# A change to a kernel

A Trainium2 kernel in Tile for eight cores. Each change is traced through the code before it is run; then its result is given, and at the end why.

## The inputs

From the reference program:

~~~python
kernel_name = 'mk_prb_d1_jaxref_r8_142960'
~~~

The reference program's inputs, by name, type and shape, before any split over the cores:

~~~text
L0_attn_x: bfloat16 [8, 1024, 128]
L0_attn_qkv_w: bfloat16 [128, 384]
L0_attn_qkv_b: bfloat16 [384]
L0_attn_gate_w: bfloat16 [128, 128]
L0_attn_gate_b: bfloat16 [128]
L0_attn_ln_g: bfloat16 [128]
L0_attn_ln_b: bfloat16 [128]
L0_ffn_router_w: bfloat16 [8, 128]
L0_ffn_router_b: bfloat16 [8]
L0_ffn_temperature: bfloat16 [1]
L0_ffn_wg: bfloat16 [8, 128, 256]
L0_ffn_wp: bfloat16 [8, 128, 256]
L0_ffn_wo: bfloat16 [8, 256, 128]
~~~

## The kernel

This version passes the check below.

~~~python
import math
from concourse import mybir
from concourse.libnrt import PhysicalAddress, get_dma_mask_from_physical, logical_to_physical_core_id
F32 = mybir.dt.float32
BF16 = mybir.dt.bfloat16
AF = mybir.ActivationFunctionType
ALU = mybir.AluOpType
AX = mybir.AxisListType
LN_EPS = 1e-5
DEN_EPS = 1e-6
GATE_EPS = 1e-8
def _core(arm, rank):
    logical = arm.logical - arm.logical % 8 + rank
    return PhysicalAddress.from_phys(logical_to_physical_core_id(logical, arm.node_id_4), node_id=arm.node_id_4)
def input_shard_spec():
    return {"L0_attn_x": (("core_a", "core_b", "hbm"), None, None)}
def kernel(tc, ins, outs):
    nc = tc.nc
    x_d = ins["L0_attn_x"]
    out = outs[0]
    T, D, E, FF, J = 1024, 128, 8, 256, 8
    with tc.sbuf_pool(name="const", bufs=1) as cp, tc.sbuf_pool(name="work", bufs=2) as wp, \
            tc.sbuf_pool(name="small", bufs=1) as sp, \
            tc.psum_pool(name="psm", bufs=6) as psm, tc.psum_pool(name="pso", bufs=1) as pso:
        def med(name, shape, dt=F32):
            return psm.tile(shape, dt, tag="m", name=name)
        def rtr(name, shape, dt=F32):
            return pso.tile(shape, dt, tag="o1", name=name)
        x_nat = cp.tile([128, J, D], BF16, name="x_nat")
        xs_src = x_d[0].rearrange("(c p i) d -> p c (i d)", p=128, i=2)
        xv = x_nat[:].rearrange("p (c i) d -> p c (i d)", i=2)
        vec = cp.tile([32, 128], BF16, name="vec")
        rbt = cp.tile([128, 16], BF16, name="rbt")
        wqkv = cp.tile([128, 512], BF16, name="wqkv")
        vec2 = cp.tile([32, 128], BF16, name="vec2")
        row = cp.tile([1, 256], BF16, name="row")
        qb = ins["L0_attn_qkv_b"]
        vlg = cp.tile([1, 128], BF16, name="vlg")
        wg = cp.tile([128, E, FF], BF16, name="wg")
        wgs = ins["L0_ffn_wg"].rearrange("e d f -> d e f")
        nc.sync.dma_start(out=xv[:, 0:2, :], in_=xs_src[:, 0:2, :])
        nc.sync.dma_start(out=vec[0:8, :], in_=ins["L0_ffn_router_w"][:, :])
        nc.sync.dma_start(out=xv[:, 2:4, :], in_=xs_src[:, 2:4, :])
        nc.sync.dma_start(out=rbt[:, 8:9], in_=ins["L0_ffn_temperature"][:].unsqueeze(0).to_broadcast([128, 1]))
        nc.sync.dma_start(out=vlg[:, :], in_=ins["L0_attn_ln_g"][:].unsqueeze(0))
        nc.sync.dma_start(out=wqkv[:, 0:384], in_=ins["L0_attn_qkv_w"][:, :])
        nc.sync.dma_start(out=wqkv[:, 384:512], in_=ins["L0_attn_gate_w"][:, :])
        nc.sync.dma_start(out=rbt[:, 0:8], in_=ins["L0_ffn_router_b"][:].unsqueeze(0).to_broadcast([128, 8]))
        nc.sync.dma_start(out=vec2[0:1, :], in_=ins["L0_attn_ln_b"][:].unsqueeze(0))
        nc.sync.dma_start(out=vec2[1:2, :], in_=ins["L0_attn_gate_b"][:].unsqueeze(0))
        nc.sync.dma_start(out=vec2[2:5, :], in_=qb.rearrange("(a d) -> a d", a=3))
        nc.sync.dma_start(out=row[0:1, :], in_=qb[128:384].unsqueeze(0))
        wpj = cp.tile([128, E, FF], BF16, name="wpj")
        wo = cp.tile([128, E, 2, D], BF16, name="wo")
        wps = ins["L0_ffn_wp"].rearrange("e d f -> d e f")
        wos = ins["L0_ffn_wo"].rearrange("e (c p) d -> p e c d", p=128)
        for dst, src in ((wg, wgs), (wpj, wps), (wo, wos)):
            for h in range(2):
                s = slice(4 * h, 4 * h + 4)
                nc.sync.dma_start(out=dst[:, s], in_=src[:, s])
        def smt(name, shape, dt=F32):
            return sp.tile(shape, dt, name=name)
        identf = cp.tile([128, 128], F32, name="identf")
        ident = cp.tile([128, 128], BF16, name="ident")
        warm = cp.tile([128, 512], BF16, name="warm")
        mask = cp.tile([128, 2, 2, 128], BF16, name="mask")
        ones = cp.tile([128, 512], BF16, name="ones")
        onesf = cp.tile([128, 128], F32, name="onesf")
        onesd = cp.tile([128, 128], BF16, name="onesd")
        vaug = cp.tile([128, J, D + 1], BF16, name="vaug")
        cst = cp.tile([128, 4], F32, name="cst")
        dmy = cp.tile([128, 1], F32, name="dmy")
        V, A, G, PE = nc.vector, nc.scalar, nc.gpsimd, nc.tensor
        H = [slice(0, 512), slice(512, 1024)]
        brow = smt("brow", [128, 256], BF16)
        def bj(a):
            return a.unsqueeze(2).to_broadcast([128, J, E])
        def be(a):
            return a.unsqueeze(1).to_broadcast([128, J, E])
        ET = mybir.EngineType
        order = tc.manual_schedule(engines={ET.PE, ET.Activation, ET.DVE, ET.Pool})
        order.__enter__()
        V.memset(ident[:], 1.0)
        G.affine_select(out=ident[:], in_=ident[:], compare_op=ALU.is_equal, fill=0.0, base=0,
                        pattern=[[-1, 128]], channel_multiplier=1)
        V.memset(warm[:], 0.0)
        V.memset(cst[:, 0:1], LN_EPS)
        V.memset(cst[:, 1:2], LN_EPS * LN_EPS)
        V.memset(cst[:, 2:3], math.log(2.0))
        A.activation(out=dmy[:], in_=cst[:, 0:1], func=AF.Sqrt)
        warm_ps = pso.tile([128, 512], F32, tag="o1", name="warm_ps")
        for _ in range(4):
            PE.matmul(out=warm_ps[:], lhsT=warm[:, 0:128], rhs=warm[:], start=True, stop=True)
        V.memset(onesd[:], 1.0 / D)
        V.memset(onesf[:], 1.0)
        V.memset(vaug[:, :, D:D + 1], 1.0)
        V.memset(ones[:], 1.0)
        G.memset(brow[:], 0.0)
        V.tensor_copy(out=identf[:], in_=ident[:])
        G.memset(mask[:], 1.0)
        G.affine_select(out=mask[:], in_=mask[:], compare_op=ALU.is_ge, fill=0.0, base=0,
                        pattern=[[0, 2], [0, 2], [1, 128]], channel_multiplier=-1)
        G.affine_select(out=mask[:, 1, 0, :], in_=mask[:, 1, 0, :], compare_op=ALU.is_ge, fill=0.0, base=-1,
                        pattern=[[1, 128]], channel_multiplier=-1)
        st = smt("st", [128, J, 6])
        xrT = cp.tile([128, J, 128], BF16, name="xrT")
        pv = rtr("pv", [128, 8], BF16)
        PE.transpose(out=pv[:], in_=vec[0:8, :], identity=ident[0:8, 0:8])
        mu, var, dm = smt("mu", [128, J]), smt("var", [128, J]), smt("dm", [128, J])
        rwT, itemp, wc = smt("rwT", [128, 8], BF16), smt("itemp", [128, 1]), smt("wc", [128, 8])
        w3, bT = smt("w3", [128, 24], BF16), smt("bT", [128, 8])
        raw_ps = {}
        def raw_t(h):
            pt = med("pt", [128, 4, 128], BF16)
            for jj in range(4):
                PE.transpose(out=pt[:, jj, :], in_=x_nat[:, 4 * h + jj, :], identity=ident[:])
            raw_ps[h] = pt
        def raw_t_copy(h):
            A.copy(out=xrT[:, 4 * h:4 * h + 4, :], in_=raw_ps[h][:])
        def bn(j):
            V.bn_stats(out=st[:, j, :], in_=x_nat[:, j, :])
        def warmup(n):
            wt = med("warm_t", [128, 512])
            for _ in range(n):
                PE.matmul(out=wt[:], lhsT=warm[:, 0:128], rhs=warm[:], start=True, stop=True)
        sqs, rstd, s2, ms2 = smt("sqs", [128, 2, J]), smt("rstd", [128, J]), smt("s2", [128, J]), smt("ms2", [128, J])
        xn2 = cp.tile([128, J, D], BF16, name="xn2")
        xnT = cp.tile([128, T], BF16, name="xnT")
        lngc, cols, lnb = smt("lngc", [128, 1]), smt("cols", [128, 8]), smt("lnb", [128, 1], BF16)
        wqs, pws = smt("wqs", [128, 512], BF16), smt("pws", [128, 8])
        HJ = [slice(0, 4), slice(4, 8)]
        def var1(h):
            V.tensor_tensor(out=dm[:, HJ[h]], in0=st[:, HJ[h], 1], in1=st[:, HJ[h], 4], op=ALU.subtract)
            V.tensor_tensor(out=var[:, HJ[h]], in0=st[:, HJ[h], 2], in1=st[:, HJ[h], 5], op=ALU.add)
        def var2(h):
            V.scalar_tensor_tensor(out=dm[:, HJ[h]], in0=dm[:, HJ[h]], scalar=0.25, in1=dm[:, HJ[h]],
                                   op0=ALU.mult, op1=ALU.mult)
        def var3(h):
            V.scalar_tensor_tensor(out=var[:, HJ[h]], in0=var[:, HJ[h]], scalar=1.0 / D, in1=dm[:, HJ[h]],
                                   op0=ALU.mult, op1=ALU.add)
        def sqrt2(h):
            A.activation(out=sqs[:, 1, HJ[h]], in_=var[:, HJ[h]], func=AF.Sqrt, bias=cst[:, 1:2], scale=1.0 + LN_EPS)
        def s2_step(h):
            V.reciprocal(out=s2[:, HJ[h]], in_=sqs[:, 1, HJ[h]])
        def mu_step(h):
            G.tensor_tensor(out=mu[:, HJ[h]], in0=st[:, HJ[h], 1], in1=st[:, HJ[h], 4], op=ALU.add)
        def ms2_step(h):
            V.scalar_tensor_tensor(out=ms2[:, HJ[h]], in0=mu[:, HJ[h]], scalar=-0.5, in1=s2[:, HJ[h]],
                                   op0=ALU.mult, op1=ALU.mult)
        def xn2_step(eng, j):
            eng.tensor_scalar(out=xn2[:, j, :], in0=x_nat[:, j, :], scalar1=s2[:, j:j + 1],
                              scalar2=ms2[:, j:j + 1], op0=ALU.mult, op1=ALU.add)
        def mm_xnT(h):
            pt = med("pt", [128, 512], BF16)
            for jj in range(4):
                PE.transpose(out=pt[:, jj * 128:(jj + 1) * 128], in_=xn2[:, 4 * h + jj, :], identity=ident[:])
            return pt
        bcol = smt("bcol", [128, 4])
        qT = cp.tile([128, T], BF16, name="qT")
        kT = cp.tile([128, T], BF16, name="kT")
        th = cp.tile([128, T], F32, name="th")
        kk = cp.tile([128, T], F32, name="kk")
        ek = cp.tile([128, T], F32, name="ek")
        eqx = cp.tile([128, T], F32, name="eqx")
        qpos = cp.tile([128, 512], F32, name="qpos")
        pgs, pks, pqs, pvs = {}, {}, {}, {}
        def mm_gate(h):
            pgs[h] = med("pg", [128, 512])
            PE.matmul(out=pgs[h][:], lhsT=wqs[:, 384:512], rhs=xnT[:, H[h]], start=True, stop=True)
        def mm_k(h):
            pks[h] = med("pk", [128, 512])
            PE.matmul(out=pks[h][:], lhsT=wqs[:, 128:256], rhs=xnT[:, H[h]], start=True, stop=False)
            PE.matmul(out=pks[h][:], lhsT=brow[:, 0:128], rhs=ones[:], start=False, stop=True)
        def mm_q(h):
            pqs[h] = pso.tile([128, 512], F32, tag="o0", name="pq1") if h else med("pq", [128, 512])
            PE.matmul(out=pqs[h][:], lhsT=wqs[:, 0:128], rhs=xnT[:, H[h]], start=True, stop=True)
        def mm_v(h):
            pvs[h] = med("pvv", [128, 4, 128])
            for jj in range(4):
                j = 4 * h + jj
                o = pvs[h][:, jj, :]
                PE.matmul(out=o, lhsT=xnT[:, j * 128:(j + 1) * 128], rhs=wqs[:, 256:384],
                          start=(jj == 0), stop=False, skip_group_check=True)
                PE.matmul(out=o, lhsT=ones[:, 0:128], rhs=brow[:, 128:256], start=False, stop=(jj == 3),
                          skip_group_check=True)
        def a_tanh(h):
            A.activation(out=th[:, H[h]], in_=pgs[h][:], func=AF.Tanh, scale=0.5, bias=bcol[:, 2:3])
        def v_kk(h):
            V.scalar_tensor_tensor(out=kk[:, H[h]], in0=th[:, H[h]], scalar=1.0, in1=pks[h][:],
                                   op0=ALU.add, op1=ALU.mult)
        def g_mk(h):
            G.tensor_scalar(out=ek[:, H[h]], in0=kk[:, H[h]], scalar1=0.0, scalar2=None, op0=ALU.min)
            G.tensor_scalar(out=kk[:, H[h]], in0=kk[:, H[h]], scalar1=0.0, scalar2=None, op0=ALU.max)
        def a_rk(h):
            A.activation(out=ek[:, H[h]], in_=kk[:, H[h]], func=AF.Relu, scale=-0.5)
        def a_ek(h):
            A.activation(out=ek[:, H[h]], in_=ek[:, H[h]], func=AF.Exp, scale=0.5 if h == 0 else -1.0,
                         bias=cst[:, 2:3])
        def v_kT(h):
            V.scalar_tensor_tensor(out=kT[:, H[h]], in0=kk[:, H[h]], scalar=2.0, in1=ek[:, H[h]],
                                   op0=ALU.add, op1=ALU.max)
        def g_pk(h):
            G.tensor_scalar(out=kk[:, H[h]], in0=kk[:, H[h]], scalar1=0.0, scalar2=None, op0=ALU.max)
        def g_kT(h):
            G.tensor_tensor(out=kT[:, H[h]], in0=kk[:, H[h]], in1=ek[:, H[h]], op=ALU.add)
        def a_rq(h):
            A.activation(out=eqx[:, H[h]], in_=pqs[h][:], func=AF.Relu, scale=-1.0, bias=bcol[:, 0:1])
        def a_eq(h):
            A.activation(out=eqx[:, H[h]], in_=eqx[:, H[h]], func=AF.Exp, scale=-1.0)
        def a_pq(h):
            A.activation(out=qpos[:], in_=pqs[h][:], func=AF.Relu, bias=bcol[:, 3:4])
        def g_qT(h):
            G.tensor_tensor(out=qT[:, H[h]], in0=qpos[:], in1=eqx[:, H[h]], op=ALU.add)
        def v_qT(h):
            V.scalar_tensor_tensor(out=qT[:, H[h]], in0=pqs[h][:], scalar=bcol[:, 1:2], in1=eqx[:, H[h]],
                                   op0=ALU.add, op1=ALU.max)
        def a_v(h):
            A.copy(out=vaug[:, 4 * h:4 * h + 4, 0:D], in_=pvs[h][:])
        rg = cp.tile([128, 2, E, 2, 512], BF16, name="rg")
        pgm = {}
        def mm_g(b, k):
            pgm[b, k] = med("pgm", [128, 512])
            PE.matmul(out=pgm[b, k][:], lhsT=wg[:, k // 2, (k % 2) * 128:(k % 2 + 1) * 128],
                      rhs=xnT[:, H[b]], start=True, stop=True)
        def a_g(b, k):
            A.activation(out=rg[:, b, k // 2, k % 2, :], in_=pgm[b, k][:], func=AF.Relu)
        gq = [(b, k) for b in range(2) for k in range(2 * E)]
        gpos = [0, 0]
        def gm(n):
            for _ in range(n):
                if gpos[0] < len(gq):
                    mm_g(*gq[gpos[0]])
                    gpos[0] += 1
        def ga(n):
            for _ in range(n):
                if gpos[1] < gpos[0]:
                    a_g(*gq[gpos[1]])
                    gpos[1] += 1
        def pje(a):
            return a.rearrange("p j e -> p (j e)")
        def pej(a):
            return a.rearrange("p j e -> p e j")
        raw_t(0)
        A.copy(out=rwT[:], in_=pv[:])
        pw = rtr("pw", [128, 8])
        PE.matmul(out=pw[:], lhsT=onesd[:], rhs=rwT[:], start=True, stop=True)
        A.copy(out=pws[:], in_=pw[:])
        raw_t_copy(0)
        raw_t(1)
        warmup(3)
        for j in range(4):
            bn(j)
        var1(0)
        bn(4)
        var2(0)
        mu_step(0)
        bn(5)
        var3(0)
        sqrt2(0)
        raw_t_copy(1)
        G.tensor_tensor(out=wc[:], in0=rwT[:], in1=pws[:], op=ALU.subtract)
        G.tensor_copy(out=w3[:, 0:8], in_=wc[:])
        G.tensor_tensor(out=wc[:], in0=wc[:], in1=w3[:, 0:8], op=ALU.subtract)
        G.tensor_copy(out=w3[:, 8:16], in_=wc[:])
        G.tensor_tensor(out=w3[:, 16:24], in0=wc[:], in1=w3[:, 8:16], op=ALU.subtract)
        V.tensor_scalar(out=itemp[:], in0=rbt[:, 8:9], scalar1=0.1, scalar2=None, op0=ALU.max)
        bn(6)
        V.reciprocal(out=itemp[:], in_=itemp[:])
        bn(7)
        s2_step(0)
        var1(1)
        ms2_step(0)
        var2(1)
        mu_step(1)
        var3(1)
        xn2_step(V, 1)
        xn2_step(G, 2)
        A.activation(out=xn2[:, 0, :], in_=x_nat[:, 0, :], func=AF.Identity, scale=s2[:, 0:1], bias=ms2[:, 0:1])
        sqrt2(1)
        A.activation(out=sqs[:, 0, :], in_=var[:], func=AF.Sqrt, bias=cst[:, 0:1])
        xn2_step(V, 3)
        pr = pso.tile([128, J, 24], F32, tag="o0", name="pr")
        for j in range(J):
            PE.matmul(out=pr[:, j, :], lhsT=xrT[:, j, :], rhs=w3[:], start=(j == 0), stop=(j == J - 1),
                      skip_group_check=True)
        warmup(3)
        plg = med("plg", [128, 1], BF16)
        PE.transpose(out=plg[:], in_=vlg[0:1, :], identity=ident[0:1, 0:1])
        G.tensor_scalar(out=bT[:], in0=rbt[:, 0:8], scalar1=itemp[:], scalar2=None, op0=ALU.mult)
        A.activation(out=dmy[:], in_=sqs[:, 1, 0:1], func=AF.Exp, scale=0.0)
        px0 = mm_xnT(0)
        prs, sc, rm = smt("prs", [128, J, E]), smt("sc", [128, J, E]), smt("rm", [128, J])
        rsT = smt("rsT", [128, J])
        V.tensor_reduce(out=prs[:], in_=pr[:].rearrange("p j (s e) -> p j e s", s=3), axis=AX.X, op=ALU.add)
        s2_step(1)
        V.reciprocal(out=rstd[:], in_=sqs[:, 0, :])
        ms2_step(1)
        V.tensor_scalar(out=rsT[:], in0=rstd[:], scalar1=itemp[:], scalar2=None, op0=ALU.mult)
        for j in (6, 7):
            xn2_step(G, j)
        V.tensor_tensor(out=sc[:], in0=prs[:], in1=bj(rsT[:]), op=ALU.mult)
        pb = med("pb", [128, 8], BF16)
        PE.transpose(out=pb[:, 0:5], in_=vec2[0:5, :], identity=ident[0:5, 0:5])
        V.tensor_copy(out=lnb[:], in_=pb[:, 0:1])
        V.tensor_copy(out=cols[:, 0:5], in_=pb[:, 0:5])
        pbias = med("pbias", [128, 2])
        PE.matmul(out=pbias[:, 0:1], lhsT=wqkv[:, 0:128], rhs=lnb[:], start=True, stop=False, skip_group_check=True)
        PE.matmul(out=pbias[:, 1:2], lhsT=wqkv[:, 384:512], rhs=lnb[:], start=False, stop=True, skip_group_check=True)
        pbr = pso.tile([1, 256], F32, tag="o0", name="pbr")
        PE.matmul(out=pbr[:], lhsT=lnb[:], rhs=wqkv[:, 128:384], start=True, stop=False)
        PE.matmul(out=pbr[:], lhsT=ones[0:1, 0:1], rhs=row[0:1, :], start=False, stop=True)
        A.copy(out=brow[0:1, :], in_=pbr[:])
        V.tensor_tensor(out=sc[:], in0=sc[:], in1=be(bT[:]), op=ALU.add)
        V.tensor_copy(out=xnT[:, H[0]], in_=px0[:])
        V.tensor_reduce(out=rm[:], in_=sc[:], axis=AX.X, op=ALU.max)
        V.tensor_copy(out=lngc[:], in_=plg[:])
        xn2_step(V, 4)
        warmup(1)
        V.tensor_tensor(out=sc[:], in0=sc[:], in1=bj(rm[:]), op=ALU.subtract)
        xn2_step(V, 5)
        V.tensor_scalar(out=wqs[:], in0=wqkv[:], scalar1=lngc[:], scalar2=None, op0=ALU.mult)
        gm(2)
        pst = rtr("pst", [64, 128])
        PE.transpose(out=pst[:], in_=pje(sc[:]), identity=identf[:])
        px1 = mm_xnT(1)
        mm_gate(0)
        Ex = smt("Ex", [128, J, E])
        m64, cm = smt("m64", [64, 1]), smt("cm", [128, E])
        ga(1)
        A.activation(out=Ex[:], in_=sc[:], func=AF.Exp)
        A.copy(out=xnT[:, H[1]], in_=px1[:])
        V.tensor_reduce(out=m64[:], in_=pst[:], axis=AX.X, op=ALU.max)
        V.tensor_tensor(out=bcol[:, 2:3], in0=pbias[:, 1:2], in1=cols[:, 1:2], op=ALU.add)
        V.tensor_scalar(out=bcol[:, 2:3], in0=bcol[:, 2:3], scalar1=0.5, scalar2=None, op0=ALU.mult)
        V.scalar_tensor_tensor(out=bcol[:, 0:1], in0=pbias[:, 0:1], scalar=-1.0, in1=cols[:, 2:3],
                               op0=ALU.mult, op1=ALU.subtract)
        qf, mr, rs1 = smt("qf", [128, J]), smt("mr", [128, J]), smt("rs1", [128, J])
        base = cp.tile([128, J, D], F32, name="base")
        G.tensor_tensor(out=qf[:], in0=rstd[:], in1=rstd[:], op=ALU.mult)
        G.tensor_tensor(out=mr[:], in0=mu[:], in1=rstd[:], op=ALU.mult)
        G.tensor_scalar(out=rs1[:], in0=rstd[:], scalar1=1.0, scalar2=None, op0=ALU.add)
        G.tensor_tensor(out=qf[:], in0=qf[:], in1=var[:], op=ALU.mult)
        G.tensor_scalar(out=mr[:], in0=mr[:], scalar1=-0.5, scalar2=None, op0=ALU.mult)
        G.tensor_scalar(out=qf[:], in0=qf[:], scalar1=LN_EPS, scalar2=None, op0=ALU.add)
        def g_base0(js):
            for j in js:
                G.tensor_scalar(out=base[:, j, :], in0=x_nat[:, j, :], scalar1=rs1[:, j:j + 1],
                                scalar2=mr[:, j:j + 1], op0=ALU.mult, op1=ALU.add)
        r, rsum, c = smt("r", [128, J]), smt("rsum", [128, J]), smt("c", [128, E])
        K, Q, PP = (smt(n, [128, J, E]) for n in ("K", "Q", "PP"))
        rs, eq, srt = smt("rs", [128, J]), smt("eq", [128, J, E]), smt("srt", [128, J, 8])
        def colsum():
            pc = rtr("pc", [128, J, E])
            PE.matmul(out=pje(pc[:]), lhsT=onesf[:], rhs=pje(PP[:]), start=True, stop=True)
            return pc
        def colnorm(pc):
            V.tensor_reduce(out=c[:], in_=pej(pc[:]), axis=AX.X, op=ALU.add)
            V.reciprocal(out=c[:], in_=c[:])
            V.tensor_tensor(out=Q[:], in0=PP[:], in1=be(c[:]), op=ALU.mult)
        def rownorm():
            V.tensor_reduce(out=rsum[:], in_=Q[:], axis=AX.X, op=ALU.add)
            V.reciprocal(out=r[:], in_=rsum[:])
            V.tensor_tensor(out=PP[:], in0=Q[:], in1=bj(r[:]), op=ALU.mult)
        a_tanh(0)
        pmb = rtr("pmb", [128, J, E])
        PE.matmul(out=pje(pmb[:]), lhsT=m64[:].to_broadcast([64, 128]), rhs=identf[0:64, 0:64], start=True, stop=True)
        gm(1)
        mm_gate(1)
        mm_k(0)
        mm_q(0)
        V.tensor_reduce(out=rsum[:], in_=Ex[:], axis=AX.X, op=ALU.add)
        V.reciprocal(out=r[:], in_=rsum[:])
        V.tensor_scalar(out=bcol[:, 1:2], in0=bcol[:, 0:1], scalar1=-1.0, scalar2=1.0, op0=ALU.mult, op1=ALU.add)
        V.tensor_scalar(out=bcol[:, 3:4], in0=bcol[:, 0:1], scalar1=-1.0, scalar2=None, op0=ALU.mult)
        V.tensor_reduce(out=cm[:], in_=pej(pmb[:]), axis=AX.X, op=ALU.max)
        V.tensor_tensor(out=sc[:], in0=sc[:], in1=be(cm[:]), op=ALU.subtract)
        A.activation(out=K[:], in_=sc[:], func=AF.Exp)
        a_tanh(1)
        ga(1)
        a_rq(0)
        a_eq(0)
        ga(1)
        V.tensor_tensor(out=PP[:], in0=K[:], in1=bj(r[:]), op=ALU.mult)
        pc = colsum()
        v_kk(0)
        g_mk(0)
        gm(1)
        mm_k(1)
        gm(1)
        warmup(1)
        ga(1)
        colnorm(pc)
        rownorm()
        pc = colsum()
        v_kk(1)
        mm_q(1)
        gm(2)
        a_ek(0)
        g_kT(0)
        ga(1)
        a_rk(1)
        a_ek(1)
        ga(2)
        colnorm(pc)
        gm(2)
        rownorm()
        pc = colsum()
        g_pk(1)
        v_qT(0)
        k_nat = cp.tile([128, 6, D], BF16, name="k_nat")
        mm_v(0)
        ga(2)
        mm_v(1)
        gm(1)
        def mm_knat(js):
            ptk = med("ptk", [128, len(js), 128], BF16)
            for n_, j in enumerate(js):
                PE.transpose(out=ptk[:, n_, :], in_=kT[:, j * 128:(j + 1) * 128], identity=ident[:])
            A.copy(out=k_nat[:, js[0]:js[-1] + 1, :], in_=ptk[:])
        ATm = cp.tile([128, 4, 2, 2, 128], BF16, name="ATm")
        att = cp.tile([128, 4, 2, D], F32, name="att")
        pas = {}
        def mm_a(ch):
            pas[ch] = rtr("pa", [128, 2, 256])
            for i in range(2):
                j = 2 * ch + i
                PE.matmul(out=pas[ch][:, i, :], lhsT=kT[:, j * 128:(j + 1) * 128],
                          rhs=qT[:, ch * 256:(ch + 1) * 256], start=(i == 0), stop=(i == 1), skip_group_check=True)
        def v_mask(ch):
            V.tensor_tensor(out=ATm[:, ch].rearrange("p a b t -> p (a b t)"),
                            in0=pas[ch][:].rearrange("p a t -> p (a t)"),
                            in1=mask[:].rearrange("p a b t -> p (a b t)"), op=ALU.mult)
        a_v(0)
        a_v(1)
        mm_knat(range(4))
        colnorm(pc)
        Qq = smt("Qq", [128, J, E])
        G.tensor_tensor(out=Qq[:], in0=Q[:], in1=bj(qf[:]), op=ALU.mult)
        g_kT(1)
        mm_a(0)
        gm(1)
        V.tensor_reduce(out=rs[:], in_=Q[:], axis=AX.X, op=ALU.add)
        for j in range(J):
            V.max(out=srt[:, j, :], in_=Q[:, j, :])
        V.tensor_scalar(out=srt[:, :, 2], in0=rs[:], scalar1=GATE_EPS, scalar2=GATE_EPS, op0=ALU.add, op1=ALU.mult)
        V.tensor_tensor(out=eq[:], in0=Q[:], in1=srt[:, :, 1:2].to_broadcast([128, J, E]), op=ALU.is_ge)
        V.tensor_reduce(out=rs[:], in_=srt[:, :, 0:3], axis=AX.X, op=ALU.add)
        V.tensor_tensor(out=eq[:], in0=Qq[:], in1=eq[:], op=ALU.mult)
        V.reciprocal(out=rs[:], in_=rs[:])
        wgt = smt("wgt", [128, J, E], BF16)
        V.tensor_tensor(out=wgt[:], in0=eq[:], in1=bj(rs[:]), op=ALU.mult)
        wT8 = smt("wT8", [8, T], BF16)
        xg = cp.tile([128, 2, E, 512], BF16, name="xg")
        def w_rows(h):
            pw8 = med("pw8", [8, 512], BF16)
            for jj in range(4):
                PE.transpose(out=pw8[:, jj * 128:(jj + 1) * 128], in_=wgt[:, 4 * h + jj, :], identity=ident[:])
            A.copy(out=wT8[:, H[h]], in_=pw8[:])
        def x_first(e):
            pgb = med("pgb", [128, 512], BF16)
            for j in range(4):
                PE.transpose(out=pgb[:, j * 128:(j + 1) * 128], in_=wgt[:, j, e:e + 1].to_broadcast([128, 128]),
                             identity=ident[:])
            V.tensor_tensor(out=xg[:, 0, e, :], in0=pgb[:], in1=xnT[:, H[0]], op=ALU.mult)
        x_first(0)
        w_rows(0)
        x_first(1)
        x_first(2)
        Gb = cp.tile([128, E, T], BF16, name="Gb")
        every = cp.tile([128, 8, T], BF16, name="every")
        mine2 = cp.tile([128, T], BF16, name="mine")
        mine = mine2[:].rearrange("p (b f) -> p b f", b=2)
        rden = smt("rden", [128, 4, 2])
        po = {}
        po[0] = pso.tile([128, 4, D], F32, tag="o0", name="po0")
        hs, pps, phs, pns = {}, {}, {}, {}
        def via_act(b, k):
            return k % 4 == 3 if b == 0 else k % 2 == 1
        def x_vec(b, e):
            V.tensor_tensor(out=xg[:, b, e, :], in0=xnT[:, H[b]], in1=Gb[:, e, H[b]], op=ALU.mult)
        def x_dma(b, e):
            nc.sync.dma_start(out=Gb[:, e, H[b]],
                              in_=wT8[e:e + 1, H[b]].unsqueeze(1).to_broadcast([1, 128, 512]))
        def x_pool(b, e):
            G.tensor_tensor(out=xg[:, b, e, :], in0=xnT[:, H[b]], in1=Gb[:, e, H[b]], op=ALU.mult)
        def mm_p(b, k):
            pps[b, k] = med("pp", [128, 512])
            PE.matmul(out=pps[b, k][:], lhsT=wpj[:, k // 2, (k % 2) * 128:(k % 2 + 1) * 128], rhs=xg[:, b, k // 2, :],
                      start=True, stop=True)
            if via_act(b, k):
                phs[b, k] = wp.tile([128, 512], BF16, tag="ph", bufs=4, name="ph")
                A.copy(out=phs[b, k][:], in_=pps[b, k][:])
        def h_mul(b, k):
            hs[b, k] = wp.tile([128, 512], BF16, tag="h", bufs=6, name="h")
            src = phs[b, k] if via_act(b, k) else pps[b, k]
            V.tensor_tensor(out=hs[b, k][:], in0=src[:], in1=rg[:, b, k // 2, k % 2, :], op=ALU.mult)
        def mm_o(b, k):
            for jj in range(4):
                PE.matmul(out=po[b][:, jj, :], lhsT=hs[b, k][:, jj * 128:(jj + 1) * 128],
                          rhs=wo[:, k // 2, k % 2, :], start=(k == 0 and jj == 0),
                          stop=(k == 2 * E - 1 and jj == 3), skip_group_check=True)
        def fin(b):
            V.tensor_tensor(out=mine[:, b, :].rearrange("p (j d) -> p j d", j=4), in0=po[b][:],
                            in1=base[:, 4 * b:4 * b + 4, :], op=ALU.add)
        def mm_n(ch):
            pns[ch] = (med if ch % 2 else rtr)("pn", [128, 2, D + 1])
            for i in range(2):
                j = 2 * ch + i
                for ip in range(2):
                    PE.matmul(out=pns[ch][:, i, :], lhsT=ATm[:, ch, ip, i, :], rhs=vaug[:, 2 * ch + ip, :],
                              start=(ip == 0 and i == 0), stop=False, skip_group_check=True)
                if ch:
                    PE.matmul(out=pns[ch][:, i, :], lhsT=qT[:, j * 128:(j + 1) * 128], rhs=S[:, ch - 1, :],
                              start=False, stop=False, skip_group_check=True)
        def v_den(ch):
            V.tensor_scalar(out=rden[:, ch, :], in0=pns[ch][:, :, D], scalar1=2.0 * DEN_EPS, scalar2=None, op0=ALU.add)
        def v_rec(ch):
            V.reciprocal(out=rden[:, ch, :], in_=rden[:, ch, :])
        def v_att(ch):
            V.tensor_tensor(out=att[:, ch], in0=pns[ch][:, :, 0:D],
                            in1=rden[:, ch, :].unsqueeze(2).to_broadcast([128, 2, D]), op=ALU.mult)
        def g_base(ch):
            bs = base[:, 2 * ch:2 * ch + 2, :]
            G.tensor_tensor(out=bs, in0=bs, in1=att[:, ch], op=ALU.add)
        for e in range(3, E):
            x_dma(0, e)
        g_base0(range(8))
        for e in range(3, E):
            x_pool(0, e)
        S = cp.tile([128, 3, D + 1], BF16, name="S")
        pS = med("pS", [128, D + 1])
        def s_step(ch):
            for i in range(2):
                j = 2 * ch + i
                PE.matmul(out=pS[:], lhsT=k_nat[:, j, :], rhs=vaug[:, j, :], start=(j == 0), stop=(j == 5),
                          skip_group_check=True)
            A.copy(out=S[:, ch, :], in_=pS[:])
        mm_p(0, 0)
        mm_p(0, 1)
        a_rq(1)
        a_eq(1)
        ga(1)
        mm_p(0, 2)
        N = 2 * E
        O_AT = {1: [0], 2: [1], 3: []}
        A_AT = {4: 1, 5: 2, 7: 3}
        M_AT = {3: 0, 5: 1, 6: 2, 8: 3}
        N_AT = {9: 0, 10: 1, 12: 2, 14: 3}
        for k in range(N + 2):
            if k + 3 < N:
                mm_p(0, k + 3)
            if k < N:
                gm(1)
            if k - 2 in N_AT:
                v_den(N_AT[k - 2])
            if k < N:
                h_mul(0, k)
                ga(2 if k == 2 else 1)
            if k == 1:
                v_qT(1)
            if k == 4:
                w_rows(1)
                for e in range(E):
                    x_dma(1, e)
                mm_knat(range(4, 6))
            if k in M_AT:
                v_mask(M_AT[k])
            if k - 2 in N_AT:
                v_rec(N_AT[k - 2])
            if k - 3 in N_AT:
                v_att(N_AT[k - 3])
                g_base(N_AT[k - 3])
            if k in (5, 7, 9, 11, 13, 15):
                x_pool(1, (k - 5) // 2)
            if k in (4, 5, 6):
                s_step(k - 4)
            for ko in O_AT.get(k, [k - 2] if k > 3 else []):
                mm_o(0, ko)
            if k in A_AT:
                mm_a(A_AT[k])
            if k in N_AT:
                mm_n(N_AT[k])
        for e in range(6, E):
            x_pool(1, e)
        def xa2(s_, e):
            return 0 < e < E - 1 if s_ else e % 2 == 1
        def mm_p2(s_, e):
            w = slice(s_ * 256, s_ * 256 + 256)
            pps[s_, e] = med("pp", [128, 2, 256])
            for f in range(2):
                PE.matmul(out=pps[s_, e][:, f, :], lhsT=wpj[:, e, f * 128:(f + 1) * 128], rhs=xg[:, 1, e, w],
                          start=(f == 0), stop=(f == 1), skip_group_check=True)
            if xa2(s_, e):
                phs[s_, e] = wp.tile([128, 2, 256], BF16, tag="ph", bufs=4, name="ph")
                A.copy(out=phs[s_, e][:], in_=pps[s_, e][:])
        def h_mul2(s_, e):
            hs[s_, e] = wp.tile([128, 2, 256], BF16, tag="h", bufs=6, name="h")
            src = phs[s_, e] if xa2(s_, e) else pps[s_, e]
            for f in ([slice(0, 1), slice(1, 2)] if (s_, e) == (1, E - 1) else [slice(0, 2)]):
                V.tensor_tensor(out=hs[s_, e][:, f], in0=src[:, f], in1=rg[:, 1, e, f, s_ * 256:s_ * 256 + 256],
                                op=ALU.mult)
        def mm_o2(s_, e):
            for f in range(2):
                for jj in range(2):
                    PE.matmul(out=po2[s_][:, jj, :], lhsT=hs[s_, e][:, f, jj * 128:(jj + 1) * 128],
                              rhs=wo[:, e, f, :], start=(e == 0 and f == 0 and jj == 0),
                              stop=(e == E - 1 and f == 1 and jj == 1), skip_group_check=True)
        def fin2(s_):
            V.tensor_tensor(out=mine[:, 1, s_ * 256:s_ * 256 + 256].rearrange("p (j d) -> p j d", j=2),
                            in0=po2[s_][:], in1=base[:, 4 + 2 * s_:6 + 2 * s_, :], op=ALU.add)
        po2 = {0: pso.tile([128, 2, D], F32, tag="o1", name="po1")}
        seq = [(s_, e) for s_ in range(2) for e in range(E)]
        for i in range(3):
            mm_p2(*seq[i])
        for i in range(len(seq) + 1):
            if i + 3 < len(seq):
                mm_p2(*seq[i + 3])
            gm(2)
            if i < len(seq):
                h_mul2(*seq[i])
            ga(2)
            if i >= 1:
                mm_o2(*seq[i - 1])
            if i == 2:
                fin(0)
                po2[1] = pso.tile([128, 2, D], F32, tag="o0", name="po2")
            if i == E:
                fin2(0)
        fin2(1)
        order.__exit__(None, None, None)
        pieces = [(0, 512), (512, 768), (768, 1024)]
        with tc.collective(replica_groups=[list(range(8))], shared_outs=[every[:]], sems=3) as cc_:
            for arm in tc.SwitchCoreId([ET.Pool, ET.SP], n=128):
                rank = arm.logical % 8
                root = _core(arm, 0)
                masks = [get_dma_mask_from_physical(_core(arm, r_).phys, root.phys) for r_ in range(8)]
                total = sum(bin(m_).count("1") for m_ in masks[1:])
                if rank:
                    for n_, (lo, hi) in enumerate(pieces):
                        cc_.remote_dma(every[:, rank, lo:hi], mine2[:, lo:hi], remote_sem=cc_.sems[n_], pid=root.pnc,
                                       routing_id=root.rid, dma_engine_mask=masks[rank])
                else:
                    cc_.wait_entry_barrier(synchronizes=[every[:]])
                    for n_, (lo, hi) in enumerate(pieces):
                        def rows(a, b_):
                            return out[a:b_, lo:hi, :].rearrange("r (c p i) d -> p r c (i d)", p=128, i=2)
                        c_ = (hi - lo) // 256
                        nc.sync.dma_start(out=rows(0, 1)[:, 0], in_=mine2[:, lo:hi].rearrange("p (c f) -> p c f", c=c_))
                        cc_.wait_inc(cc_.sems[n_], total, acquire=[every[:, :, lo:hi]])
                        if c_ == 1:
                            for a, b_ in ((1, 4), (4, 8)):
                                nc.sync.dma_start(out=rows(a, b_)[:, :, 0, :], in_=every[:, a:b_, lo:hi])
                        else:
                            for rr in range(1, 8):
                                nc.sync.dma_start(out=rows(rr, rr + 1)[:, 0],
                                                  in_=every[:, rr, lo:hi].rearrange("p (c f) -> p c f", c=c_))
~~~

## The check

Each version is built for the chip and then run in the instruction-level simulator with its race detector on. The run must end, and the outputs must be finite and agree with the reference within bounds. A version can fail by a data race, a semaphore race, a deadlock, NaN or inf, wrong values, a read of memory that it has not written, or a refusal by the build. The simulator fills memory that was never written with NaN and refuses most reads of bytes that still belong to an earlier tile. Tile gives a tile its slot at its first write; tiles of one tag take their slots in the order in which the code first writes them, while other ready work may be reordered; a deadlock over slots is found when the kernel is built.

## Change 1, to the kernel above

~~~diff
--- before.py
+++ after.py
@@ -36,8 +36,6 @@
         row = cp.tile([1, 256], BF16, name="row")
         qb = ins["L0_attn_qkv_b"]
         vlg = cp.tile([1, 128], BF16, name="vlg")
-        wg = cp.tile([128, E, FF], BF16, name="wg")
-        wgs = ins["L0_ffn_wg"].rearrange("e d f -> d e f")
         nc.sync.dma_start(out=xv[:, 0:2, :], in_=xs_src[:, 0:2, :])
         nc.sync.dma_start(out=vec[0:8, :], in_=ins["L0_ffn_router_w"][:, :])
         nc.sync.dma_start(out=xv[:, 2:4, :], in_=xs_src[:, 2:4, :])
@@ -50,14 +48,16 @@
         nc.sync.dma_start(out=vec2[1:2, :], in_=ins["L0_attn_gate_b"][:].unsqueeze(0))
         nc.sync.dma_start(out=vec2[2:5, :], in_=qb.rearrange("(a d) -> a d", a=3))
         nc.sync.dma_start(out=row[0:1, :], in_=qb[128:384].unsqueeze(0))
-        wpj = cp.tile([128, E, FF], BF16, name="wpj")
-        wo = cp.tile([128, E, 2, D], BF16, name="wo")
-        wps = ins["L0_ffn_wp"].rearrange("e d f -> d e f")
-        wos = ins["L0_ffn_wo"].rearrange("e (c p) d -> p e c d", p=128)
-        for dst, src in ((wg, wgs), (wpj, wps), (wo, wos)):
-            for h in range(2):
-                s = slice(4 * h, 4 * h + 4)
-                nc.sync.dma_start(out=dst[:, s], in_=src[:, s])
+        wgp = cp.tile([128, 2, 4, 2 * FF], BF16, name="wgp")
+        wos = cp.tile([128, 4, 4, D], BF16, name="wos")
+        for dst, src, n in ((wgp[:, :, :, 0:FF], "L0_ffn_wg", 2), (wgp[:, :, :, FF:2 * FF], "L0_ffn_wp", 2),
+                            (wos[:], "L0_ffn_wo", 4)):
+            for b in range(2):
+                for eh in range(2):
+                    p0 = 32 * (2 * b + eh)
+                    sv = ins[src][4 * eh:4 * eh + 4].rearrange("r (s b g) f -> b g s r f", s=n, b=2)
+                    for s_ in range(n):
+                        nc.sync.dma_start(out=dst[p0:p0 + 32, s_], in_=sv[b][:, s_])
         def smt(name, shape, dt=F32):
             return sp.tile(shape, dt, name=name)
         identf = cp.tile([128, 128], F32, name="identf")
@@ -102,6 +102,17 @@
                         pattern=[[0, 2], [0, 2], [1, 128]], channel_multiplier=-1)
         G.affine_select(out=mask[:, 1, 0, :], in_=mask[:, 1, 0, :], compare_op=ALU.is_ge, fill=0.0, base=-1,
                         pattern=[[1, 128]], channel_multiplier=-1)
+        xz = cp.tile([128, 2, T], BF16, name="xz")
+        G.memset(xz[64:128, 0, :], 0.0)
+        G.memset(xz[0:64, 1, :], 0.0)
+        pat = smt("pat", [128, 32], BF16)
+        G.memset(pat[:], 0.0)
+        for i in range(4):
+            G.affine_select(out=pat[:], in_=pat[:], compare_op=ALU.not_equal, fill=float(16 ** i), base=127 - i,
+                            pattern=[[-4, 32]], channel_multiplier=-1)
+        bsel = smt("bsel", [128, 1])
+        for g_ in range(4):
+            G.memset(bsel[32 * g_:32 * g_ + 32, :], 8.0 * 4369.0 * (g_ % 2))
         st = smt("st", [128, J, 6])
         xrT = cp.tile([128, J, 128], BF16, name="xrT")
         pv = rtr("pv", [128, 8], BF16)
@@ -216,26 +227,10 @@
                                    op0=ALU.add, op1=ALU.max)
         def a_v(h):
             A.copy(out=vaug[:, 4 * h:4 * h + 4, 0:D], in_=pvs[h][:])
-        rg = cp.tile([128, 2, E, 2, 512], BF16, name="rg")
-        pgm = {}
-        def mm_g(b, k):
-            pgm[b, k] = med("pgm", [128, 512])
-            PE.matmul(out=pgm[b, k][:], lhsT=wg[:, k // 2, (k % 2) * 128:(k % 2 + 1) * 128],
-                      rhs=xnT[:, H[b]], start=True, stop=True)
-        def a_g(b, k):
-            A.activation(out=rg[:, b, k // 2, k % 2, :], in_=pgm[b, k][:], func=AF.Relu)
-        gq = [(b, k) for b in range(2) for k in range(2 * E)]
-        gpos = [0, 0]
         def gm(n):
-            for _ in range(n):
-                if gpos[0] < len(gq):
-                    mm_g(*gq[gpos[0]])
-                    gpos[0] += 1
+            warmup(n)
         def ga(n):
-            for _ in range(n):
-                if gpos[1] < gpos[0]:
-                    a_g(*gq[gpos[1]])
-                    gpos[1] += 1
+            pass
         def pje(a):
             return a.rearrange("p j e -> p (j e)")
         def pej(a):
@@ -334,6 +329,9 @@
         V.tensor_scalar(out=bcol[:, 2:3], in0=bcol[:, 2:3], scalar1=0.5, scalar2=None, op0=ALU.mult)
         V.scalar_tensor_tensor(out=bcol[:, 0:1], in0=pbias[:, 0:1], scalar=-1.0, in1=cols[:, 2:3],
                                op0=ALU.mult, op1=ALU.subtract)
+        for h in range(2):
+            for s_ in range(2):
+                nc.sync.dma_start(out=xz[64 * s_:64 * s_ + 64, s_, H[h]], in_=xnT[64 * s_:64 * s_ + 64, H[h]])
         qf, mr, rs1 = smt("qf", [128, J]), smt("mr", [128, J]), smt("rs1", [128, J])
         base = cp.tile([128, J, D], F32, name="base")
         G.tensor_tensor(out=qf[:], in0=rstd[:], in1=rstd[:], op=ALU.mult)
@@ -434,71 +432,69 @@
         a_v(1)
         mm_knat(range(4))
         colnorm(pc)
-        Qq = smt("Qq", [128, J, E])
-        G.tensor_tensor(out=Qq[:], in0=Q[:], in1=bj(qf[:]), op=ALU.mult)
         g_kT(1)
         mm_a(0)
         gm(1)
+        U16 = mybir.dt.uint16
+        idx, idb = smt("idx", [128, J, 8], U16), smt("idb", [128, J, 2], BF16)
+        wgt = smt("wgt", [128, J, 2])
+        tags = cp.tile([128, J, 3, 32], U16, name="tags")
         V.tensor_reduce(out=rs[:], in_=Q[:], axis=AX.X, op=ALU.add)
         for j in range(J):
             V.max(out=srt[:, j, :], in_=Q[:, j, :])
+        for j in range(J):
+            V.max_index(out=idx[:, j, :], in_max=srt[:, j, :], in_values=Q[:, j, :])
+        def tag_set(js):
+            pt = med("ptag", [128, len(js), 3, 32])
+            V.tensor_copy(out=idb[:, js[0]:js[-1] + 1, :], in_=idx[:, js[0]:js[-1] + 1, 0:2])
+            for n_, j in enumerate(js):
+                for o_, c_, lo, hi in ((0, 0, 0, 128), (1, 1, 0, 128), (2, 0, 0, 64), (2, 1, 64, 128)):
+                    PE.matmul(out=pt[lo:hi, n_, o_, :], lhsT=idb[:, j, c_:c_ + 1].to_broadcast([128, hi - lo]), rhs=pat[:],
+                              start=(n_ == 0 and o_ == 0), stop=(n_ == len(js) - 1 and hi == 128 and o_ == 2),
+                              skip_group_check=True)
+            V.tensor_scalar(out=tags[:, js[0]:js[-1] + 1].rearrange("p a b c -> p (a b c)"),
+                            in0=pt[:].rearrange("p a b c -> p (a b c)"), scalar1=bsel[:], scalar2=None, op0=ALU.add)
+        tag_set(range(2))
         V.tensor_scalar(out=srt[:, :, 2], in0=rs[:], scalar1=GATE_EPS, scalar2=GATE_EPS, op0=ALU.add, op1=ALU.mult)
-        V.tensor_tensor(out=eq[:], in0=Q[:], in1=srt[:, :, 1:2].to_broadcast([128, J, E]), op=ALU.is_ge)
         V.tensor_reduce(out=rs[:], in_=srt[:, :, 0:3], axis=AX.X, op=ALU.add)
-        V.tensor_tensor(out=eq[:], in0=Qq[:], in1=eq[:], op=ALU.mult)
         V.reciprocal(out=rs[:], in_=rs[:])
-        wgt = smt("wgt", [128, J, E], BF16)
-        V.tensor_tensor(out=wgt[:], in0=eq[:], in1=bj(rs[:]), op=ALU.mult)
-        wT8 = smt("wT8", [8, T], BF16)
-        xg = cp.tile([128, 2, E, 512], BF16, name="xg")
-        def w_rows(h):
-            pw8 = med("pw8", [8, 512], BF16)
-            for jj in range(4):
-                PE.transpose(out=pw8[:, jj * 128:(jj + 1) * 128], in_=wgt[:, 4 * h + jj, :], identity=ident[:])
-            A.copy(out=wT8[:, H[h]], in_=pw8[:])
-        def x_first(e):
-            pgb = med("pgb", [128, 512], BF16)
-            for j in range(4):
-                PE.transpose(out=pgb[:, j * 128:(j + 1) * 128], in_=wgt[:, j, e:e + 1].to_broadcast([128, 128]),
-                             identity=ident[:])
-            V.tensor_tensor(out=xg[:, 0, e, :], in0=pgb[:], in1=xnT[:, H[0]], op=ALU.mult)
-        x_first(0)
-        w_rows(0)
-        x_first(1)
-        x_first(2)
-        Gb = cp.tile([128, E, T], BF16, name="Gb")
+        V.tensor_tensor(out=rs[:], in0=rs[:], in1=qf[:], op=ALU.mult)
+        V.tensor_tensor(out=wgt[:], in0=srt[:, :, 0:2], in1=rs[:].unsqueeze(2).to_broadcast([128, J, 2]), op=ALU.mult)
+        tag_set(range(2, 5))
+        tag_set(range(5, J))
         every = cp.tile([128, 8, T], BF16, name="every")
         mine2 = cp.tile([128, T], BF16, name="mine")
         mine = mine2[:].rearrange("p (b f) -> p b f", b=2)
         rden = smt("rden", [128, 4, 2])
         po = {}
         po[0] = pso.tile([128, 4, D], F32, tag="o0", name="po0")
-        hs, pps, phs, pns = {}, {}, {}, {}
-        def via_act(b, k):
-            return k % 4 == 3 if b == 0 else k % 2 == 1
-        def x_vec(b, e):
-            V.tensor_tensor(out=xg[:, b, e, :], in0=xnT[:, H[b]], in1=Gb[:, e, H[b]], op=ALU.mult)
-        def x_dma(b, e):
-            nc.sync.dma_start(out=Gb[:, e, H[b]],
-                              in_=wT8[e:e + 1, H[b]].unsqueeze(1).to_broadcast([1, 128, 512]))
-        def x_pool(b, e):
-            G.tensor_tensor(out=xg[:, b, e, :], in0=xnT[:, H[b]], in1=Gb[:, e, H[b]], op=ALU.mult)
-        def mm_p(b, k):
-            pps[b, k] = med("pp", [128, 512])
-            PE.matmul(out=pps[b, k][:], lhsT=wpj[:, k // 2, (k % 2) * 128:(k % 2 + 1) * 128], rhs=xg[:, b, k // 2, :],
-                      start=True, stop=True)
-            if via_act(b, k):
-                phs[b, k] = wp.tile([128, 512], BF16, tag="ph", bufs=4, name="ph")
-                A.copy(out=phs[b, k][:], in_=pps[b, k][:])
-        def h_mul(b, k):
-            hs[b, k] = wp.tile([128, 512], BF16, tag="h", bufs=6, name="h")
-            src = phs[b, k] if via_act(b, k) else pps[b, k]
-            V.tensor_tensor(out=hs[b, k][:], in0=src[:], in1=rg[:, b, k // 2, k % 2, :], op=ALU.mult)
-        def mm_o(b, k):
-            for jj in range(4):
-                PE.matmul(out=po[b][:, jj, :], lhsT=hs[b, k][:, jj * 128:(jj + 1) * 128],
-                          rhs=wo[:, k // 2, k % 2, :], start=(k == 0 and jj == 0),
-                          stop=(k == 2 * E - 1 and jj == 3), skip_group_check=True)
+        pns = {}
+        pgp, hT = {}, {}
+        rg = {}
+        def mm_gp(j):
+            for c_ in range(2):
+                pgp[j, c_] = med("pgp", [128, 2 * FF])
+                for s_ in range(2):
+                    PE.matmul_sparse(out=pgp[j, c_][:], lhsT=xz[:, s_, j * 128:(j + 1) * 128], tags=tags[:, j, c_, :],
+                                     rhs=wgp[:, s_], start=(s_ == 0), stop=(s_ == 1))
+        def h_mul(j):
+            rg[j] = wp.tile([128, 4, 2, 64], BF16, tag="h", bufs=3, name="h")
+            for c_ in range(2):
+                t = wp.tile([128, FF], BF16, tag="rg", bufs=4, name="rg")
+                A.activation(out=t[:], in_=pgp[j, c_][:, 0:FF], func=AF.Relu, scale=wgt[:, j, c_:c_ + 1])
+                V.tensor_tensor(out=rg[j][:, :, c_, :], in0=pgp[j, c_][:, FF:2 * FF].rearrange("p (s f) -> p s f", s=4),
+                                in1=t[:].rearrange("p (s f) -> p s f", s=4), op=ALU.mult)
+        def mm_t(j):
+            ph = med("ph", [128, 4, 128], BF16)
+            for s_ in range(4):
+                PE.transpose(out=ph[:, s_, :], in_=rg[j][:, s_].rearrange("p c f -> p (c f)"), identity=ident[:])
+            hT[j] = wp.tile([128, 4, 128], BF16, tag="hT", bufs=3, name="hT")
+            A.copy(out=hT[j][:], in_=ph[:])
+        def mm_o(j):
+            b, jj = (0, j) if j < 4 else (1 + (j - 4) // 2, j % 2)
+            for s_ in range(4):
+                PE.matmul_sparse(out=po[b][:, jj, :], lhsT=hT[j][:, s_, :], tags=tags[:, j, 2, :], rhs=wos[:, s_],
+                                 start=(s_ == 0), stop=(s_ == 3))
         def fin(b):
             V.tensor_tensor(out=mine[:, b, :].rearrange("p (j d) -> p j d", j=4), in0=po[b][:],
                             in1=base[:, 4 * b:4 * b + 4, :], op=ALU.add)
@@ -522,11 +518,7 @@
         def g_base(ch):
             bs = base[:, 2 * ch:2 * ch + 2, :]
             G.tensor_tensor(out=bs, in0=bs, in1=att[:, ch], op=ALU.add)
-        for e in range(3, E):
-            x_dma(0, e)
         g_base0(range(8))
-        for e in range(3, E):
-            x_pool(0, e)
         S = cp.tile([128, 3, D + 1], BF16, name="S")
         pS = med("pS", [128, D + 1])
         def s_step(ch):
@@ -535,97 +527,44 @@
                 PE.matmul(out=pS[:], lhsT=k_nat[:, j, :], rhs=vaug[:, j, :], start=(j == 0), stop=(j == 5),
                           skip_group_check=True)
             A.copy(out=S[:, ch, :], in_=pS[:])
-        mm_p(0, 0)
-        mm_p(0, 1)
         a_rq(1)
         a_eq(1)
-        ga(1)
-        mm_p(0, 2)
-        N = 2 * E
-        O_AT = {1: [0], 2: [1], 3: []}
-        A_AT = {4: 1, 5: 2, 7: 3}
-        M_AT = {3: 0, 5: 1, 6: 2, 8: 3}
-        N_AT = {9: 0, 10: 1, 12: 2, 14: 3}
-        for k in range(N + 2):
-            if k + 3 < N:
-                mm_p(0, k + 3)
-            if k < N:
-                gm(1)
-            if k - 2 in N_AT:
-                v_den(N_AT[k - 2])
-            if k < N:
-                h_mul(0, k)
-                ga(2 if k == 2 else 1)
-            if k == 1:
-                v_qT(1)
-            if k == 4:
-                w_rows(1)
-                for e in range(E):
-                    x_dma(1, e)
-                mm_knat(range(4, 6))
-            if k in M_AT:
-                v_mask(M_AT[k])
-            if k - 2 in N_AT:
-                v_rec(N_AT[k - 2])
-            if k - 3 in N_AT:
-                v_att(N_AT[k - 3])
-                g_base(N_AT[k - 3])
-            if k in (5, 7, 9, 11, 13, 15):
-                x_pool(1, (k - 5) // 2)
-            if k in (4, 5, 6):
-                s_step(k - 4)
-            for ko in O_AT.get(k, [k - 2] if k > 3 else []):
-                mm_o(0, ko)
-            if k in A_AT:
-                mm_a(A_AT[k])
-            if k in N_AT:
-                mm_n(N_AT[k])
-        for e in range(6, E):
-            x_pool(1, e)
-        def xa2(s_, e):
-            return 0 < e < E - 1 if s_ else e % 2 == 1
-        def mm_p2(s_, e):
-            w = slice(s_ * 256, s_ * 256 + 256)
-            pps[s_, e] = med("pp", [128, 2, 256])
-            for f in range(2):
-                PE.matmul(out=pps[s_, e][:, f, :], lhsT=wpj[:, e, f * 128:(f + 1) * 128], rhs=xg[:, 1, e, w],
-                          start=(f == 0), stop=(f == 1), skip_group_check=True)
-            if xa2(s_, e):
-                phs[s_, e] = wp.tile([128, 2, 256], BF16, tag="ph", bufs=4, name="ph")
-                A.copy(out=phs[s_, e][:], in_=pps[s_, e][:])
-        def h_mul2(s_, e):
-            hs[s_, e] = wp.tile([128, 2, 256], BF16, tag="h", bufs=6, name="h")
-            src = phs[s_, e] if xa2(s_, e) else pps[s_, e]
-            for f in ([slice(0, 1), slice(1, 2)] if (s_, e) == (1, E - 1) else [slice(0, 2)]):
-                V.tensor_tensor(out=hs[s_, e][:, f], in0=src[:, f], in1=rg[:, 1, e, f, s_ * 256:s_ * 256 + 256],
-                                op=ALU.mult)
-        def mm_o2(s_, e):
-            for f in range(2):
-                for jj in range(2):
-                    PE.matmul(out=po2[s_][:, jj, :], lhsT=hs[s_, e][:, f, jj * 128:(jj + 1) * 128],
-                              rhs=wo[:, e, f, :], start=(e == 0 and f == 0 and jj == 0),
-                              stop=(e == E - 1 and f == 1 and jj == 1), skip_group_check=True)
+        v_qT(1)
         def fin2(s_):
             V.tensor_tensor(out=mine[:, 1, s_ * 256:s_ * 256 + 256].rearrange("p (j d) -> p j d", j=2),
-                            in0=po2[s_][:], in1=base[:, 4 + 2 * s_:6 + 2 * s_, :], op=ALU.add)
-        po2 = {0: pso.tile([128, 2, D], F32, tag="o1", name="po1")}
-        seq = [(s_, e) for s_ in range(2) for e in range(E)]
-        for i in range(3):
-            mm_p2(*seq[i])
-        for i in range(len(seq) + 1):
-            if i + 3 < len(seq):
-                mm_p2(*seq[i + 3])
-            gm(2)
-            if i < len(seq):
-                h_mul2(*seq[i])
-            ga(2)
-            if i >= 1:
-                mm_o2(*seq[i - 1])
-            if i == 2:
+                            in0=po[1 + s_][:], in1=base[:, 4 + 2 * s_:6 + 2 * s_, :], op=ALU.add)
+        def attend(ch):
+            v_den(ch)
+            v_rec(ch)
+            v_att(ch)
+            g_base(ch)
+        for i in range(J + 2):
+            if i < J:
+                mm_gp(i)
+                h_mul(i)
+            if i < 4:
+                v_mask(i)
+            if i < 3:
+                mm_a(i + 1)
+            if i == 1:
+                mm_knat(range(4, 6))
+            if 1 <= i <= 3:
+                s_step(i - 1)
+            if 2 <= i <= 5:
+                mm_n(i - 2)
+            if 3 <= i <= 6:
+                attend(i - 3)
+            if i == 6:
+                po[1] = pso.tile([128, 2, D], F32, tag="o1", name="po1")
+            if 1 <= i <= J:
+                mm_t(i - 1)
+            if i >= 2:
+                mm_o(i - 2)
+            if i == 5:
                 fin(0)
-                po2[1] = pso.tile([128, 2, D], F32, tag="o0", name="po2")
-            if i == E:
+            if i == 7:
                 fin2(0)
+                po[2] = pso.tile([128, 2, D], F32, tag="o0", name="po2")
         fin2(1)
         order.__exit__(None, None, None)
         pieces = [(0, 512), (512, 768), (768, 1024)]
~~~

### Trace

1. Hunks in order.
   - Weights: `wg`, `wpj`, `wo` go. `wgp` [128,2,4,512] and `wos` [128,4,4,128], both BF16, are loaded in 32-partition blocks.
   - Constants: `xz` [128,2,1024], `pat`, `bsel`.
   - `rg`, `mm_g`, `a_g` go. `gm(n)` becomes `warmup(n)` on tag "m"; `ga` becomes empty.
   - Four DMAs copy `xnT` halves into `xz`.
   - Routing: `Qq`, the `eq` mask, `xg`, `Gb`, `wT8` go. `idx`, `idb`, `tags` and three `tag_set` calls (tag "m") come.
   - FFN: `mm_gp`, `h_mul`, `mm_t`, `mm_o` on tags "m", "h", "rg", "hT".
   - Main loops: one loop `for i in range(J + 2)` re-times `v_mask`, `mm_a`, `mm_n`, `attend`, `po` on tags "o0" and "o1" (one slot each).

2. Weight loads. For `wgp`, n=2: d = 64s+32b+g, so `sv[b][:, s_]` is [32,4,256], and `dst[p0:p0+32, s_]` has that shape. p0 takes 0, 32, 64, 96, so all partitions are written for both s_. For `wos`, n=4 gives 256 = 4·2·32, a source of [32,4,128] and a destination of the same shape. No byte is left unwritten.

3. `xz`. Is each half filled before `mm_gp`? `G.memset(xz[64:128, 0, :], 0.0)` and `G.memset(xz[0:64, 1, :], 0.0)` cover the complement of the DMAs into `xz[64*s_:64*s_+64, s_, H[h]]`. The DMAs come after both writes of `xnT` (V copy for H[0], `A.copy` of `px1` for H[1]), and Tile makes the semaphores. It closes there.

4. Tag arithmetic. `pat` holds 16^0 to 16^3 (at most 4096) and indices reach 7, all exact in bf16. The sum is at most 7·4369 = 30583; `bsel` adds 8·4369 = 34952 in odd quadrants, so the maximum is 65535, which fits uint16. Partition starts of 0 and 64 are legal quadrant starts. `pt` for 3 columns is 3·3·32·4 = 1152 bytes, under one 2 KiB bank. The sole `start` covers all 128 partitions, and later first matmuls find cleared bits and overwrite. How `matmul_sparse` decodes the tags is not printed, and the Trainium skill does not say.

5. `wgt` and `srt`. `srt[:, :, 2]` is overwritten only after the eight `max_index` reads, and the gate is top two × `rs` × `qf`. `qf` is complete on Pool earlier. In order.

6. Tag "o0". `pq1` is read last by `v_qT(1)`, now before the loop. `po[0]` is first written by `mm_o(0)` at i=2 and read by `fin(0)` at i=5, after `mm_o(3)`. `po[2]` is first written at i=8. The turnover is clean.

7. Tag "o1", one slot: `pso` has `bufs=1`, and `rtr` gives tag "o1". Before the loop, `mm_a(0)` fills `pas[0]`. Trips by hand:
   - i=0: PE `mm_gp(0)`; DVE `h_mul(0)`, `v_mask(0)` frees `pas[0]`; PE `mm_a(1)` takes the slot.
   - i=1: `h_mul(1)`, `v_mask(1)` frees; `mm_a(2)` takes it. `mm_knat` and `s_step(0)` use tag "m".
   - i=2: `mm_gp(2)`, `h_mul(2)`, `v_mask(2)` frees; `mm_a(3)` takes it for `pas[3]`. Then `if 2 <= i <= 5: mm_n(i - 2)` runs `mm_n(0)`.
   The question is which slot `mm_n(0)` needs. `pns[ch] = (med if ch % 2 else rtr)("pn", ...)`: ch=0 selects `rtr`, tag "o1", while `pas[3]` still holds it.

8. Who releases `pas[3]`? Its only reader is `v_mask(3)`, called at i=3 (`if i < 4: v_mask(i)`). In trip 3 the order is `mm_gp(3)`, `h_mul(3)`, then `v_mask(3)`. So on DVE `v_mask(3)` sits behind the two `tensor_tensor`s of `h_mul(3)`, which read `pgp[3, c_]`. `pgp[3, c_]` is written by `mm_gp(3)` on PE, traced after `mm_n(0)`.

9. Could either engine pass the blocked instruction? `tc.manual_schedule(engines={ET.PE, ET.Activation, ET.DVE, ET.Pool})` covers PE and DVE until `order.__exit__`, which stands after the loop, so written order holds on both. The cycle: `mm_n(0)` waits for the slot of `pas[3]` → `v_mask(3)` → `h_mul(3)` → `mm_gp(3)` → behind `mm_n(0)` on PE. Even if `v_mask(3)` were free of `h_mul(3)`, it would have to move ahead of it on DVE, which the manual order denies. TensorE's pull-ahead concerns weight loads only; the Trainium skill's TensorE page keeps MATMULs in program order.

10. Against the former timing: `A_AT` put `mm_a(3)` at k=7, `M_AT` put `v_mask(3)` at k=8, and `N_AT` put `mm_n(0)` at k=9. The mask came a trip before the new "o1" tile. The new loop starts `mm_n` one trip before the last mask, so the former gap is gone.

11. The rest of "o1": `pns[0]` would be read by `attend(0)` at i=3, `pns[2]` taken at i=4 and read at i=5, `po[1]` first written at i=6 and read by `fin2(0)` at i=7. Those are orderly; only the `pas[3]`/`pns[0]` pair collides.

12. Tag "m" (6 slots): `pgp` pairs are read within the same trip, `pS` spans i=1 to 3, `pns[1]` spans i=3 to 4, and `ph` is copied at once. No second jam appears. Tags "h" (3), "rg" (4) and "hT" (3) turn over within two trips.

13. `S` order: `s_step(0..2)` at i=1..3 precede `mm_n(1..3)` at i=3..5, and `k_nat[:, 4:6]` is written at i=1. `base` for `fin(0)` needs `attend(0)` and `attend(1)`, at i=3 and 4. Values would be in order.

14. Weighing: the slot cycle between `pas[3]` and `pns[0]` holds on every schedule that keeps the manual order, and it is found while slots are assigned, before any value is computed. The unprinted rules of the sparse matmul are the only rival for an earlier refusal. The forecast is a deadlock over the single "o1" slot at i=2, found by the build.

Verdict before the run: it deadlocks (chance of passing: 4 in 100).

### Result

The version deadlocked.

~~~text
concourse.bass_interp.DeadlockException: Deadlock detected!
Tile pn_662 (needed by I-663, InstMatmult from kernel.py::506) is waiting for a slot of tag 'o1' of pool 'pso' (bufs=1); all of that tag's slots are held by pa_656.
If the tiles on a line above must be live at the same time, raise bufs= for their tag or give some of them another tag.
Core 0, ins I-664, InstMatmult from kernel.py::506 deadlocked waiting for instruction I-663, InstMatmult from kernel.py::506 to start in instruction I-664
Core 0, ins I-665, InstMatmult from kernel.py::506 deadlocked waiting for instruction I-664, InstMatmult from kernel.py::506 to start in instruction I-665
Core 0, ins I-668, InstMatmult from kernel.py::490 deadlocked waiting for instruction I-666, InstMatmult from kernel.py::506 to start in instruction I-668
Core 0, ins I-669, InstMatmult from kernel.py::490 deadlocked waiting for instruction I-668, InstMatmult from kernel.py::490 to start in instruction I-669
Core 0, ins I-670, InstMatmult from kernel.py::490 deadlocked waiting for instruction I-668, InstMatmult from kernel.py::490 to start in instruction I-670
Core 0, ins I-671, InstMatmult from kernel.py::490 deadlocked waiting for instruction I-669, InstMatmult from kernels/tile_own_0
~~~

## Trying a fix

Steps 7 to 9 found it: `pn_662`, needed by I-663 at line 506, is `pns[0]`, and `pa_656`, the holder of tag 'o1', is `pas[3]`. A repair must put `mm_n(0)` behind `v_mask(3)`; shifting `mm_n` and `attend` one trip also keeps the later "o1" turnovers ordered.

~~~diff
--- before.py
+++ after.py
@@ -551,8 +551,8 @@
             if 1 <= i <= 3:
                 s_step(i - 1)
-            if 2 <= i <= 5:
-                mm_n(i - 2)
             if 3 <= i <= 6:
-                attend(i - 3)
+                mm_n(i - 3)
+            if 4 <= i <= 7:
+                attend(i - 4)
             if i == 6:
                 po[1] = pso.tile([128, 2, D], F32, tag="o1", name="po1")
~~~

At i=3 `v_mask(3)` now precedes `mm_n(0)`, and its `h_mul(3)` needs only the earlier `mm_gp(3)`. `pns[0]` frees at i=4 before `pns[2]` at i=5, which frees at i=6 before `mm_o(4)` writes `po[1]`. `attend(1)` still precedes `fin(0)` at i=5, and `attend(2)` precedes `fin2(0)`. Tag "m" stays under six slots. The remaining risk is a fault in the sparse matmuls or their tags that the deadlock hid. Chance of passing: 72 in 100.

The patched version passed the check.

The run confirms that the shift of `mm_n` and `attend` cures the deadlock for the check; the patched version was not run on a chip. "A repair must put `mm_n(0)` behind `v_mask(3)`" is too strong: the message also offers another tag or more `bufs=`. The eight PSUM banks are all taken, six by "m" and one each by "o0" and "o1", so a second "o1" slot would have to come from "m". Writing `v_mask(3)` after `mm_a(3)` and ahead of `mm_n(0)` at i=2 would meet the quoted sentence without the shift. This rewrite was not run. The shift gives up one trip of lead: `attend(1)` now stands in the trip of `fin(0)`.

## Why change 1 failed

The deciding rule is that a tile of a one-slot tag waits for the last reader of the tile before it, and that under `tc.manual_schedule` PE and DVE keep the written order. It comes from `bufs=1` of `pso`, the printed build rules and message, and the kernel's `tc.manual_schedule`, which lists PE and DVE. Before the change `M_AT` wrote the last mask ahead of the first `mm_n`, so the slot was free in time.

On a chip. The build stops while the instructions are being ordered, so no program exists and nothing reaches a chip.

The trace in hindsight. The forecast was right. Steps 7 to 9 decided it, and the message names the same tag, holder and waiter. Step 11 says "only the `pas[3]`/`pns[0]` pair collides". In the patched version `pas`, `pns[0]`, `pns[2]` and `po[1]` all still share "o1" and the build passes, which bears this out with `mm_n` and `attend` one trip later than step 11 counts. The pass also shows for the simulator that the tags of step 4 give values within the bounds, though how `matmul_sparse` decodes them stays unprinted.

To carry over. When a loop is re-timed under a manual schedule, list for each one-slot tag the last reader of the old tile and the first write of the next, and check that the reader, with all that it needs and queues behind on its own engine, can run without that write or anything queued behind the write. Writing the reader and all of that before the write is the simple way to be sure.
